# A change to a kernel

A Trainium2 kernel in raw Bass. Each change is traced through the code before it is run; then its result is given, and at the end why.

## The inputs

From the reference program:

~~~python
kernel_name = 'mk_prb_d2_jaxref_r8_0c3c84'
~~~

The reference program's inputs, by name, type and shape:

~~~text
L0_attn_x: float32 [8, 512, 128]
L0_attn_Q: float32 [64, 128, 16]
L0_attn_K: float32 [64, 128, 16]
L0_attn_V: float32 [64, 128, 16]
L0_attn_W: float32 [128, 64, 16]
L0_ffn_router_weight: float32 [32, 128]
L0_ffn_e_score_bias: float32 [32]
L0_ffn_gate_up_proj: float32 [32, 128, 128]
L0_ffn_down_proj: float32 [32, 128, 64]
L0_ffn_shared_gate_w: float32 [128, 128]
L0_ffn_shared_up_w: float32 [128, 128]
L0_ffn_shared_down_w: float32 [128, 128]
L1_attn_norm_w: float32 [128]
L1_attn_Wq: float32 [128, 128]
L1_attn_Wk: float32 [128, 64]
L1_attn_Wv: float32 [128, 64]
L1_attn_Wo: float32 [128, 128]
L1_attn_gate: float32 []
L1_attn_log_temperature: float32 []
L1_ffn_qweights: int32 [6, 128, 128]
L1_ffn_scales: float32 [6, 128, 8]
L1_ffn_biases: float32 [6, 128]
L1_ffn_lora_a: float32 [6, 32, 128]
L1_ffn_lora_b: float32 [6, 128, 32]
L1_ffn_ln_gamma: float32 [3, 128]
L1_ffn_ln_beta: float32 [3, 128]
~~~

## The kernel

This version passes the check below. Parts that the changes do not touch are left out, as marked.

~~~python
from contextlib import ExitStack
import concourse.bass as bass
from concourse import mybir
F32 = mybir.dt.float32
F32R = mybir.dt.float32r
BF16 = mybir.dt.bfloat16
I32 = mybir.dt.int32
U32 = mybir.dt.uint32
ACT = mybir.ActivationFunctionType
ALU = mybir.AluOpType
AX = mybir.AxisListType.X
P = 128
B, T, D = 8, 512, 128
TILES = T // P
H0, DQ = 16, 64
PAIRS = H0 // 2
E, I, TOPK = 32, 64, 6
# ... lines 18 to 20 left out
R, GROUP, NLIN = 32, 16, 6
# ... lines 22 to 32 left out
ROUNDS0 = B * PAIRS
TT = B * TILES
# ... lines 35 to 45 left out
ROUNDS1 = B * 2
# ... lines 47 to 53 left out
class Chain:
    def __init__(self, eng, sem, base):
        self.eng, self.sem, self.base, self.n = eng, sem, base, 0
    def step(self, ins):
        ins.then_inc(self.sem, 1)
        self.n += 1
        self.eng.wait_ge(self.sem, self.base + self.n)
        return self
def build(nc, a, out_dram):
    with ExitStack() as ctx:
        def sb(name, shape, dt=F32):
            return ctx.enter_context(nc.sbuf_tensor(name, shape, dt))
        def sem(name):
            return ctx.enter_context(nc.semaphore(name))
        x_all = sb("x_all", [P, B, TILES, D])
        v_all = sb("v_all", [P, TILES, H0 * DQ])
        with ExitStack() as first:
            wqkv_hi = first.enter_context(nc.sbuf_tensor("wqkv_hi", [P, 3, PAIRS, P], F32R))
            with ExitStack() as raw:
                wqkv_raw = raw.enter_context(nc.sbuf_tensor("wqkv_raw", [P, 3, PAIRS, P], F32))
            wqkv_lo = first.enter_context(nc.sbuf_tensor("wqkv_lo", [P, 3, PAIRS, P], F32R))
        pt1 = sb("pt1", [P, 2, TILES, TILES, P])
        wqkv_rest = sb("wqkv_rest", [P, 2 * 3 * PAIRS * P - 2 * TILES * TILES * P])
        down = sb("down", [P, UNITS, D])
        w_out0 = sb("w_out0", [P, PAIRS, D])
        rw_raw = sb("rw_raw", [P, E])
        rw_hi = sb("rw_hi", [P, E], F32R)
        rw_lo = sb("rw_lo", [P, E], F32R)
        ebias = sb("ebias", [P, E])
        wqkv1 = sb("wqkv1", [P, QKV1])
        norm_w = sb("norm_w", [P, 1])
        wo1 = sb("wo1", [P, D])
        gate1 = sb("gate1", [P, 1])
        temp1 = sb("temp1", [P, 2])
        lin = sb("lin", [P, NLIN, D])
        bias_col = sb("bias_col", [P, NLIN])
        bias_bf = sb("bias_bf", [P, NLIN, D], BF16)
        bias_on = sb("bias_on", [P, P], BF16)
        ln_g = sb("ln_g", [P, BLOCKS])
        ln_b = sb("ln_b", [P, BLOCKS])
        ident = sb("ident", [P, P])
        later0 = sb("later0", [P, P // DQ, P], BF16)
        later1 = sb("later1", [P, P // HD1, P], BF16)
        hide0 = sb("hide0", [P, DQ], BF16)
        hide1 = sb("hide1", [P, HD1], BF16)
        mhalf = sb("mhalf", [P, TT])
        stats = sb("stats", [P, TT, 6])
        mv = sb("mv", [P, TT, 2])
        var = sb("var", [P, TT])
        rstd = sb("rstd", [P, TT])
        xn = sb("xn", [P, TILES, D])
        spread = xn
        xt_hi = sb("xt_hi", [P, 2, T], F32R)
        xt_lo = sb("xt_lo", [P, 2, T], F32R)
        qk_hi = sb("qk_hi", [P, 2, 2, T], F32R)
        qk_lo = sb("qk_lo", [P, 2, 2, T], F32R)
        mneg = sb("mneg", [P, 2 * TILES])
        rsum = sb("rsum", [P, 2, 2 * TILES])
        rinv0 = sb("rinv0", [P, PAIRS * 2 * TILES])
        rinv1 = sb("rinv1", [P, H1 * TILES])
        probs = sb("probs", [P, 2 * HALF])
        rrow = sb("rrow", [P, RROWS, T])
        pt = sb("pt", [P, 2, TILES, TILES, P])
        yt = sb("yt", [P, PAIRS, T])
        rl, rexp, comb = (sb(n, [P, TILES, E]) for n in ("rl", "rexp", "comb"))
        comb_et = rexp[:, :, :].rearrange("p t e -> p (t e)").rearrange("p (e t) -> p t e", t=TILES)
        combt = comb[:, :, :].rearrange("p t e -> p (t e)")
        rinv0_rows = rl[0:PAIRS * 2 * TILES, :, :].rearrange("p t e -> p (t e)")
        corr, left = (sb(n, [P, TILES, E + 2]) for n in ("corr", "left"))
        route_sum = sb("route_sum", [P, 2, TILES])
        crow = sb("crow", [P, CROWS, T])
        sg = sb("sg", [P, 2, T])
        hm = sb("hm", [P, 2, T])
        rsmall = sb("rsmall", [P, 2, TT])
# ... lines 128 to 133 stand in the diff
        with ExitStack() as first:
            gu_hi = first.enter_context(nc.sbuf_tensor("gu_hi", [P, UNITS, 2 * P], F32R))
            with ExitStack() as raw:
                gu_raw = raw.enter_context(nc.sbuf_tensor("gu_raw", [P, UNITS, 2 * P], F32))
            gu_lo = first.enter_context(nc.sbuf_tensor("gu_lo", [P, UNITS, 2 * P], F32R))
        room0 = sb("room0", [P, UNITS * 2 * P])
        room1 = sb("room1", [P, UNITS * 2 * P])
        mv_b = mv[:, :, :].rearrange("p (b t) s -> p b t s", t=TILES)
        rstd_b = rstd[:, :].rearrange("p (b t) -> p b t", t=TILES)
        flat_pt = pt[:, :, :, :, :].rearrange("p h j t q -> p (h j t q)")
        flat_yt = yt[:, :, :].rearrange("p n t -> p (n t)")
        qw = probs[:, 0:NLIN * D].rearrange("p (n d) -> p n d", n=NLIN).bitcast(I32)
        qs, bias_raw = (probs[:, k * NLIN * D:(k + 1) * NLIN * D].rearrange("p (n d) -> p n d", n=NLIN) for k in (1, 2))
        la, lb = (flat_pt[0:R, k * NLIN * D:(k + 1) * NLIN * D].rearrange("p (n d) -> p n d", n=NLIN) for k in (0, 1))
        lora = flat_pt[:, 2 * NLIN * D:3 * NLIN * D]
        room = [v_all[:, :, :].rearrange("p t n -> p (t n)"), room0[:, :], room1[:, :], flat_yt]
        def rows(v):
            return v.rearrange("p (t n) -> p t n", t=TILES)
        xn1 = [rows(room[g][:, 0:T]) for g in range(G)]
        ht = [room[g][:, T:2 * T] for g in range(G)]
        gt = [room[g][:, 2 * T:3 * T] for g in range(G)]
        zn = [rows(room[g][:, 3 * T:4 * T]) for g in range(G)]
        qkv1 = [rows(room[g][:, 4 * T:6 * T]) for g in range(G)]
        kn1 = [rows(room[g][:, 6 * T:7 * T]) for g in range(G)]
        y1t = [room[g][:, 7 * T:8 * T] for g in range(G)]
        QK = (H1 + KV1) * HD1
        sq1 = [rows(room[g][:, 6 * T:6 * T + TILES * QK]) for g in range(G)]
        psum = ctx.enter_context(nc.psum_tensor("psum", [P, 8, 512], F32))
        bank = [psum[:, i, :] for i in range(8)]
        TURN_BANK = [4, 5, 4, 5, 4]
        SUMS = bank[5]
        ACC = bank[7]
        UNIT_BANKS = [bank[0:2], bank[2:4]]
        def qk_banks(n):
            return (bank[4], bank[5]) if n < ROUNDS0 and n % PAIRS == 0 else (bank[6], bank[7])
        def rows1_bank(g):
            return bank[4] if g == G - 1 else bank[7]
        x_loaded = [sem(f"x_loaded{i}") for i in range(B)]
        wqkv_loaded = [sem(f"wqkv_loaded{i}") for i in range(3)]
# ... lines 173 to 178 stand in the diff
        ident_ready = sem("ident_ready")
        mask_ready = sem("mask_ready")
        pool_setup = sem("pool_setup")
        wqkv_hi_ready = sem("wqkv_hi_ready")
        wqkv_lo_ready = sem("wqkv_lo_ready")
        rw_hi_ready = sem("rw_hi_ready")
        rw_lo_ready = sem("rw_lo_ready")
        gu_hi_ready = sem("gu_hi_ready")
        gu_lo_ready = sem("gu_lo_ready")
        act_setup = sem("act_setup")
        lora_done = sem("lora_done")
        lora_taken = sem("lora_taken")
        lin_ready = sem("lin_ready")
        dve_chain = sem("dve_chain")
        var_ready = sem("var_ready")
        rstd_ready = sem("rstd_ready")
        row_ready = sem("row_ready")
        tr_done = sem("tr_done")
        xt_hi_ready = sem("xt_hi_ready")
        xt_lo_ready = sem("xt_lo_ready")
        logits_done = sem("logits_done")
        logits_taken = sem("logits_taken")
        rl_ready = sem("rl_ready")
        rexp_done = sem("rexp_done")
        comb_ready = sem("comb_ready")
        combt_done = sem("combt_done")
        combt_ready = sem("combt_ready")
        combt_stored = sem("combt_stored")
        crow_loaded = [sem(f"crow_loaded{i}") for i in range(CROWS)]
        qk_done = sem("qk_done")
        qk_hi_ready = sem("qk_hi_ready")
        qk_lo_ready = sem("qk_lo_ready")
        v_done = sem("v_done")
        v_taken = sem("v_taken")
        scored = sem("scored")
        max_ready = sem("max_ready")
        exp_done = sem("exp_done")
        rinv_ready = sem("rinv_ready")
        turned = sem("turned")
        pt_ready = sem("pt_ready")
        pt4_ready = sem("pt4_ready")
        spread_ready = sem("spread_ready")
        sums_turned = sem("sums_turned")
        rrow_ready = sem("rrow_ready")
        rinv0_turned = sem("rinv0_turned")
        rinv0_copied = sem("rinv0_copied")
        rinv0_stored = sem("rinv0_stored")
        rrow0_loaded = [sem(f"rrow0_loaded{i}") for i in range(RROWS)]
        y_divided = sem("y_divided")
        y_done = sem("y_done")
        y_ready = sem("y_ready")
        gu_done = sem("gu_done")
        silu_done = sem("silu_done")
        su_done = sem("su_done")
        hm_ready = sem("hm_ready")
        down_done = sem("down_done")
        acc_done = sem("acc_done")
        x1_ready = sem("x1_ready")
        rows_done = sem("rows_done")
        rows_ready = sem("rows_ready")
        x1_var_ready = sem("x1_var_ready")
        x1_rstd_ready = sem("x1_rstd_ready")
        row1_ready, tr1_done, ht_ready, xr_ready = ([sem(f"{n}{g}") for g in range(G)] for n in ("row1_ready", "tr1_done", "ht_ready", "xr_ready"))
        qkv1_done = sem("qkv1_done")
        qkv1_ready = sem("qkv1_ready")
        ss1_ready = sem("ss1_ready")
        rn1_ready = sem("rn1_ready")
        qkn_ready = sem("qkn_ready")
        lin_done = sem("lin_done")
        var1_ready = sem("var1_ready")
        nmr_ready = sem("nmr_ready")
        zn_ready = sem("zn_ready")
        znt_done = sem("znt_done")
        gt_ready = sem("gt_ready")
        f_done = sem("f_done")
        h_ready = sem("h_ready")
        ffn_done = sem("ffn_done")
        ffn_ready = sem("ffn_ready")
        stored = sem("stored")
        sums = nc.dram_tensor("sums", (B, PAIRS, 2, TILES * P), F32).ap()
        weights = nc.dram_tensor("weights", (B, E, TILES * P), F32).ap()
        def max_count(n, c):
            return n * NCH + ([1, 2, 3] if n < ROUNDS0 and n % PAIRS == 0 else [1, 3, 2])[c]
        exp_count = max_count
        def turn_count(n, s):
            return n * TURNS + [1, 2, 5, 4, 3][s]
        def turned_rows(n):
            return pt1 if n >= ROUNDS0 and n % 2 else pt
        block = ctx.enter_context(nc.Block())
# ... lines 268 to 273 stand in the diff
        GU_PIECES = [slice(0, 5), slice(5, 9), slice(9, 13), slice(13, UNITS)]
        WQKV_PIECES = [(slice(0, 2), slice(0, 1)), (slice(2, 3), slice(0, PAIRS)), (slice(0, 2), slice(1, PAIRS))]
        late_loads = [
            (down[:, :, :], a["down"]), (w_out0[:, :, :], a["w_out0"]),
            (wqkv1[:, :], a["wqkv1"]), (norm_w[:, :], a["norm_w"]), (wo1[:, :], a["wo1"]),
            (gate1[:, :], a["gate1"].partition_broadcast(P)), (temp1[:, 0:1], a["temp1"].partition_broadcast(P)),
            (bias_col[:, :], a["bias_col"]), (ln_g[:, :], a["ln_g"]), (ln_b[:, :], a["ln_b"]),
        ]
        W_LOADS = 16 * len(late_loads)
        w1_loads = [(qw, a["qw"]), (la, a["la"]), (lb, a["lb"]), (bias_raw, a["bias_row"].partition_broadcast(P))]
        w1_loads += [(qs[g * GROUP:(g + 1) * GROUP, :, :], a["qs"][g, :, :].partition_broadcast(GROUP)) for g in range(D // GROUP)]
        W1_LOADS = 16 * len(w1_loads)
        @block.sync
        def _(sp):
            def load_x(b):
                sp.dma_start(x_all[:, b, :, :], x_v[b, :, :, :]).then_inc(x_loaded[b], 16)
            wqkv_v = a["wqkv"].rearrange("p (a b n) -> p a b n", a=3, n=P)
            load_x(0)
            for i, (ab, pairs) in enumerate(WQKV_PIECES):
                sp.dma_start(wqkv_raw[:, ab, pairs, :], wqkv_v[:, ab, pairs, :]).then_inc(wqkv_loaded[i], 16)
                if i == 0:
                    sp.dma_start(rw_raw[:, :], a["router"]).then_inc(router_loaded, 16)
                    sp.dma_start(ebias[:, :], a["ebias"].partition_broadcast(P)).then_inc(router_loaded, 16)
# ... lines 297 to 304 stand in the diff
                sp.wait_ge(combt_stored, 16 * (b + 1))
            def spread_weights(b, u):
                m = b * (UNITS - 1) + u - 1
                if m >= CROWS:
                    sp.wait_ge(hm_ready, m - CROWS + 1)
                for h in range(2):
                    sp.dma_start(crow[h * I:(h + 1) * I, m % CROWS, :],
                                 weights[b, 2 * (u - 1) + h, :].partition_broadcast(I)).then_inc(crow_loaded[m % CROWS], 16)
            def store_sums(b):
                sp.wait_ge(rinv0_copied, b + 1)
                sp.dma_start(sums[b, :, :, :].rearrange("p h (t q) -> (p h t) q", q=P), rinv0_rows).then_inc(rinv0_stored, 16)
            def spread_sums0(b, p):
                n = b * PAIRS + p
                if n >= RROWS:
                    sp.wait_ge(y_divided, n - RROWS + 1)
                for h in range(2):
                    sp.dma_start(rrow[h * DQ:(h + 1) * DQ, p % RROWS, :], sums[b, p, h, :].partition_broadcast(DQ)).then_inc(rrow0_loaded[p % RROWS], 16)
            for b in range(B):
                store_weights(b)
                for u in range(1, 1 + CROWS):
                    spread_weights(b, u)
                store_sums(b)
                spread_weights(b, 1 + CROWS)
                sp.wait_ge(rinv0_stored, 16 * (b + 1))
                for p in range(RROWS):
                    spread_sums0(b, p)
                for u in range(2, UNITS):
                    if u + CROWS < UNITS:
                        spread_weights(b, u + CROWS)
                    if RROWS <= u - SUMS_AFTER + RROWS < PAIRS:
                        spread_sums0(b, u - SUMS_AFTER + RROWS)
                    if b == 0:
                        sp.wait_ge(y_done, PAIRS)
# ... lines 338 to 346 stand in the diff
            pool.memset(mhalf[:, :], -0.5).then_inc(pool_setup, 1)
            setup.n += 1
            setup.step(pool.memset(ident[:, :], 0.0))
            pool.affine_select(out=ident[:, :], in_=ident[:, :], compare_op=ALU.not_equal, fill=1.0, base=0,
                               pattern=[[-1, P]], channel_multiplier=1).then_inc(ident_ready, 1)
            def inv_sqrt0(b):
                s = slice(b * TILES, (b + 1) * TILES)
                pool.wait_ge(var_ready, b + 1)
                pool.tensor_tensor(rstd[:, s], var[:, s], mhalf[:, s], ALU.pow).then_inc(rstd_ready, 1)
            def causal_pieces(later, hide, k):
                for h in range(P // k):
                    rows_h = slice(h * k, (h + 1) * k)
                    setup.step(pool.affine_select(out=later[rows_h, :, :], in_=later[rows_h, :, :], compare_op=ALU.is_ge, fill=1.0,
                                                  base=0, pattern=[[-k, P // k], [1, P]], channel_multiplier=-1))
                    setup.step(pool.affine_select(out=hide[rows_h, :], in_=hide[rows_h, :], compare_op=ALU.not_equal, fill=NEG,
                                                  base=0, pattern=[[-1, k]], channel_multiplier=1))
            setup.step(pool.memset(later0[:, :, :], 0.0))
            setup.step(pool.memset(hide0[:, :], 0.0))
# ... lines 365 to 370 stand in the diff
                    pool.wait_ge(sums_turned, n)
                heads = rinv1[:, :].rearrange("p (h t) -> p t h", h=H1)
                pool.tensor_copy(spread[:, :, :].rearrange("p t (h m) -> p t h m", h=H1),
                                 heads.unsqueeze(3).to_broadcast([P, TILES, H1, HD1])).then_inc(spread_ready, 1)
            def divide_batch(b):
                for p in range(PAIRS):
                    n = b * PAIRS + p
                    pool.wait_ge(rrow0_loaded[n % RROWS], 32 * (n // RROWS + 1))
                    pool.wait_ge(y_ready, n + 1)
                    pool.tensor_tensor(yt[:, p, :], yt[:, p, :], rrow[:, p % RROWS, :], ALU.mult).then_inc(y_divided, 1)
            def split_gu(k):
# ... lines 382 to 387 stand in the diff
                setup.step(pool.memset(bias_on[:, :], 0.0))
                for part in range(3):
                    setup.step(pool.memset(bias_on[32 * part:32 * part + 1, :], 1.0))
                setup.step(pool.memset(later1[:, :, :], 0.0))
                setup.step(pool.memset(hide1[:, :], 0.0))
                causal_pieces(later1, hide1, HD1)
                pool.wait_ge(w1_loaded, W1_LOADS)
                for part in range(3):
                    rest = slice(32 * part, 32 * part + 32) if part else slice(0, P)
                    for k in range(part):
                        if k:
                            setup.step(pool.tensor_copy(bias_bf[rest, :, :], bias_raw[rest, :, :]))
                        setup.step(pool.tensor_tensor(bias_raw[rest, :, :], bias_raw[rest, :, :], bias_bf[rest, :, :], ALU.subtract))
                    setup.step(pool.tensor_copy(bias_bf[rest, :, :], bias_raw[rest, :, :]))
                setup.step(pool.tensor_copy(lin[:, :, :], qw))
                setup.step(pool.tensor_scalar(lin[:, :, :], lin[:, :, :], 1.0 / 7.5, -1.0, ALU.mult, ALU.add))
                setup.step(pool.tensor_tensor(lin[:, :, :], lin[:, :, :], qs, ALU.mult))
                pool.wait_ge(lora_taken, 2)
                pool.tensor_tensor(lin[:, :, :].rearrange("p i o -> p (i o)"), lin[:, :, :].rearrange("p i o -> p (i o)"), lora,
                                   ALU.add).then_inc(lin_ready, 1)
            def inv_sqrt1(b):
                s = slice(b * TILES, (b + 1) * TILES)
                pool.wait_ge(x1_var_ready, b + 1)
                setup.step(pool.tensor_tensor(rstd[:, s], var[:, s], mhalf[:, s], ALU.pow))
                pool.tensor_tensor(nmr[:, s], nmean[:, s], rstd[:, s], ALU.mult)
                setup.step(pool.tensor_tensor(rsmall[:, 1, s], rstd[:, s], rstd[:, s], ALU.mult))
                setup.step(pool.tensor_tensor(rsmall[:, 1, s], rsmall[:, 1, s], mv[:, s, 1], ALU.mult))
                setup.step(pool.tensor_scalar(rsmall[:, 1, s], rsmall[:, 1, s], EPS_RMS, None, ALU.add))
                pool.tensor_tensor(rsmall[:, 0, s], rsmall[:, 1, s], mhalf[:, s], ALU.pow).then_inc(x1_rstd_ready, 1)
            for b in range(B):
                if b < B - 1:
                    inv_sqrt0(b + 1)
                divide_batch(b)
                if b == 0:
                    second_layer_weights()
# ... lines 423 to 428 stand in the diff
                    s = slice((n0 + g) * TILES, (n0 + g + 1) * TILES)
                    pool.wait_ge(var1_ready, (q * BLOCKS + k) * G + g + 1)
                    setup.step(pool.tensor_tensor(rstd[:, s], var[:, s], mhalf[:, s], ALU.pow))
                    pool.tensor_tensor(nmr[:, s], nmean[:, s], rstd[:, s], ALU.mult).then_inc(nmr_ready, 1)
                def add_rows1(g):
                    pool.wait_ge(tr1_done[g], q + 1)
                    pool.tensor_tensor(xn1[g], xn1[g], x_all[:, n0 + g, :, :], ALU.add).then_inc(xr_ready[g], 1)
                def inv_norms(g, half):
                    c = slice(half * TILES // 2 * (H1 + KV1), (half + 1) * TILES // 2 * (H1 + KV1))
                    pool.wait_ge(ss1_ready, n0 + g + 1)
                    pool.tensor_tensor(rn1[:, g, c], ss1[:, g, c], mhalf[:, 0:TILES // 2 * (H1 + KV1)], ALU.pow).then_inc(rn1_ready, 1)
                def norm_qk(g):
                    pool.wait_ge(rn1_ready, 2 * (n0 + g) + 2)
                    rn = rn1[:, g, :].rearrange("p (t h) -> p t h", t=TILES)
                    setup.step(pool.tensor_tensor(rn[:, :, 0:H1], rn[:, :, 0:H1], temp1[:, 1:2].unsqueeze(1).to_broadcast([P, TILES, H1]), ALU.mult))
                    qv = qkv1[g][:, :, 0:H1 * HD1].rearrange("p t (h d) -> p t h d", d=HD1)
                    kv = qkv1[g][:, :, H1 * HD1:QK].rearrange("p t (h d) -> p t h d", d=HD1)
                    pool.tensor_tensor(qv, qv, rn[:, :, 0:H1].unsqueeze(3).to_broadcast([P, TILES, H1, HD1]), ALU.mult)
                    kn_v = kn1[g].rearrange("p t (h r d) -> p t h r d", r=H1 // KV1, d=HD1)
                    for r in range(H1 // KV1):
                        last = pool.tensor_tensor(kn_v[:, :, :, r, :], kv,
                                                  rn[:, :, H1:H1 + KV1].unsqueeze(3).to_broadcast([P, TILES, KV1, HD1]), ALU.mult)
                    last.then_inc(qkn_ready, 1)
                add_rows1(1)
                add_rows1(2)
                inv_sqrt(0, 0)
                inv_sqrt(0, 1)
                inv_sqrt(0, 2)
                inv_norms(0, 0)
                inv_sqrt(0, 3)
                inv_norms(0, 1)
                add_rows1(3)
                inv_sqrt(1, 0)
                norm_qk(0)
                inv_sqrt(1, 1)
                add_rows1(0)
                inv_sqrt(1, 2)
                inv_sqrt(1, 3)
                inv_norms(1, 0)
                inv_sqrt(2, 0)
                inv_sqrt(2, 1)
                inv_norms(1, 1)
                inv_sqrt(2, 2)
                inv_sqrt(2, 3)
                norm_qk(1)
                for g in range(2, G):
                    inv_norms(g, 0)
                    inv_norms(g, 1)
                    norm_qk(g)
                for g in range(G):
                    spread_sums1(n0 + g)
# ... lines 480 to 485 stand in the diff
                act.activation(table_out[:, :], mhalf[:, 0:1], func)
            act.wait_ge(pool_setup, 1)
            load_table(ACT.Exp)
            for i, (ab, pairs) in enumerate(WQKV_PIECES):
                act.wait_ge(wqkv_loaded[i], 16)
                act.activation(wqkv_hi[:, ab, pairs, :], wqkv_raw[:, ab, pairs, :], ACT.Copy).then_inc(wqkv_hi_ready, 1)
                if i == 0:
                    act.wait_ge(router_loaded, 32)
                    act.activation(rw_hi[:, :], rw_raw[:, :], ACT.Copy).then_inc(rw_hi_ready, 1)
                    act.wait_ge(tr_done, 1)
                    act.activation(xt_hi[:, 0, :], bank[4], ACT.Copy).then_inc(xt_hi_ready, 1)
            def split_gu(k):
                u = GU_PIECES[k]
                act.wait_ge(gu_loaded, 16)
                act.activation(gu_hi[:, u, :], gu_raw[:, u, :], ACT.Copy).then_inc(gu_hi_ready, 1)
            def second_layer_weights():
                act.wait_ge(w_loaded, W_LOADS)
                act.activation(wqkv1[:, :], wqkv1[:, :], ACT.Copy, scale=norm_w[:, 0:1])
                act.activation(wo1[:, :], wo1[:, :], ACT.Copy, scale=gate1[:, 0:1]).then_inc(act_setup, 1)
                act.wait_ge(lora_done, 1)
                act.activation(lora[:, 0:512], bank[4], ACT.Copy).then_inc(lora_taken, 1)
                act.activation(lora[:, 512:NLIN * D], bank[5][:, 0:NLIN * D - 512], ACT.Copy).then_inc(lora_taken, 1)
            def router_exps(b):
                act.wait_ge(rl_ready, b + 1)
                act.activation(rexp[:, :, :], rl[:, :, :], ACT.Exp).then_inc(rexp_done, 1)
            def copy_xt(b):
                act.wait_ge(tr_done, b + 1)
                act.activation(xt_hi[:, b % 2, :], bank[4], ACT.Copy).then_inc(xt_hi_ready, 1)
            def exps(rnd, c):
                act.wait_ge(max_ready, max_count(rnd, c))
                for t in CHUNKS[c]:
                    for h in range(2):
                        w, o, s = P * (t + 1), SCORE_COL[t], slice(h * TILES + t, h * TILES + t + 1)
                        last = act.activation(probs[:, h * HALF + PROB[t]:h * HALF + PROB[t] + w], bank[SCORE_BANK[c] + h][:, o:o + w],
                                              ACT.Exp, bias=mneg[:, s], accum_out=rsum[:, rnd % 2, s])
                last.then_inc(exp_done, 1)
            def take_values(b, fills):
                for f in fills:
                    t, half = f // VHALVES, f % VHALVES
                    act.wait_ge(v_done, b * FILLS + f + 1)
                    act.activation(v_all[:, t, half * 512:(half + 1) * 512], bank[4 + f % 2], ACT.Copy).then_inc(v_taken, 1)
            def round_q(n, scale):
                act.wait_ge(qk_done, n * 2 + 1)
                act.activation(qk_hi[:, n % 2, 0, :], qk_banks(n)[0], ACT.Copy, scale=scale).then_inc(qk_hi_ready, 1)
            def round_k(n):
                act.wait_ge(qk_done, n * 2 + 2)
                act.activation(qk_hi[:, n % 2, 1, :], qk_banks(n)[1], ACT.Copy).then_inc(qk_hi_ready, 1)
            def take_tile1(rnd):
                act.wait_ge(turned, turn_count(rnd, 4))
                act.activation(turned_rows(rnd)[:, :, 0:2, 1, :], bank[TURN_BANK[4]].rearrange("p (h j q) -> p h j q", h=2, q=P), ACT.Copy).then_inc(pt4_ready, 1)
            def take_sums1(n):
                act.wait_ge(sums_turned, n + 1)
                act.wait_ge(y_divided, ROUNDS0 + n)
                act.activation(rrow[:, 0, :], SUMS, ACT.Copy).then_inc(rrow_ready, 1)
            def take_sums0(b):
                act.wait_ge(rinv0_turned, b + 1)
                act.activation(rinv0_rows, SUMS[0:PAIRS * 2 * TILES, 0:P], ACT.Copy).then_inc(rinv0_copied, 1)
            def copy_y(n):
                act.wait_ge(y_done, n + 1)
                act.activation(yt[:, n % PAIRS, :], bank[6], ACT.Copy).then_inc(y_ready, 1)
            def silu(n, u):
                act.wait_ge(gu_done, n + 1)
                if u >= 3:
                    act.wait_ge(hm_ready, n // UNITS * (UNITS - 1) + u - 2)
                act.activation(sg[:, u % 2, :], UNIT_BANKS[u % 2][0], ACT.Silu).then_inc(silu_done, 1)
            def copy_combt(b):
                act.wait_ge(combt_done, b + 1)
                act.activation(combt, bank[7][:, 0:P], ACT.Copy).then_inc(combt_ready, 1)
            def first_layer(b):
                router_exps(b)
                if b == 1:
# ... lines 557 to 583 left out
                for u in range(UNITS):
                    silu(b * UNITS + u, u)
                    if b == B - 1 and u == ROWS_AFTER:
# ... lines 587 to 591 left out
                    if b < B - 1:
# ... lines 593 to 601 left out
            def norm_rows1(n0, g):
                act.wait_ge(x1_rstd_ready, n0 + g + 1)
                for t in range(TILES):
                    k = (n0 + g) * TILES + t
                    last = act.activation(xn1[g][:, t, :], x_all[:, n0 + g, t, :], ACT.Identity, scale=rstd[:, k:k + 1], bias=nmr[:, k:k + 1])
# ... lines 607 to 610 left out
            for b in range(B):
                first_layer(b)
            act.wait_ge(gu_done, B * UNITS)
# ... lines 614 to 616 left out
            for q in range(GROUPS):
# ... lines 618 to 631 left out
                    for t in range(TILES):
                        c = (n0 + g) * TILES + t
                        last = act.activation(zn[g][:, t, :], rows(bank[g])[:, t, :], ACT.Identity, scale=rstd[:, c:c + 1], bias=nmr[:, c:c + 1])
                    last.then_inc(zn_ready, 1)
                def gelu(k, g):
                    act.wait_ge(znt_done, (q * BLOCKS + k) * G + g + 1)
                    act.activation(gt[g], bank[4 + g % 2], ACT.Gelu, scale=ln_g[:, k:k + 1], bias=ln_b[:, k:k + 1]).then_inc(gt_ready, 1)
                take_ht(0)
                take_ht(2)
                take_ht(1)
                take_qkv1(0)
                norm(0, 0)
                take_ht(3)
                norm(0, 1)
                gelu(0, 0)
                norm(0, 2)
                gelu(0, 1)
                take_qkv1(1)
                norm(0, 3)
                gelu(0, 2)
                take_qkv1(2)
                gelu(0, 3)
                norm(1, 0)
                take_qkv1(3)
                gelu(1, 0)
                norm(1, 1)
                gelu(1, 1)
                round_q(ROUNDS0 + n0, 1.0)
                norm(1, 2)
                norm(1, 3)
                gelu(1, 2)
                gelu(1, 3)
                round_k(ROUNDS0 + n0)
                norm(2, 0)
                norm(2, 1)
                gelu(2, 0)
                gelu(2, 1)
                norm(2, 2)
                norm(2, 3)
                gelu(2, 2)
                gelu(2, 3)
                load_table(ACT.Exp)
                def copy_y1(g):
                    act.wait_ge(y_done, ROUNDS0 + n0 + g + 1)
                    act.activation(y1t[g], bank[6], ACT.Copy).then_inc(y_ready, 1)
                for r in range(2 * G + 1):
                    n, g, first = ROUNDS0 + n0 * 2 + r, r // 2, r % 2 == 0
                    if r == 0:
                        exps(n, 0)
                    if first and g + 1 < G:
                        round_q(ROUNDS0 + n0 + g + 1, 1.0)
                    if r:
                        take_tile1(n - 1)
                    if 0 < r < 2 * G:
                        exps(n, 0)
                    if first and g + 1 < G:
                        round_k(ROUNDS0 + n0 + g + 1)
                    if r < 2 * G:
                        exps(n, 2)
                    if first and g:
                        take_sums1(n0 + g - 1)
                        copy_y1(g - 1)
                    if r < 2 * G:
                        exps(n, 1)
                    if q + 1 < GROUPS and r >= 2 * G - 1:
                        act.wait_ge(rows_ready, n0 + r - 2 * G + 2)
                        norm_rows1(n0 + G, r - 2 * G + 1)
                if q + 1 < GROUPS:
                    act.wait_ge(rows_ready, n0 + G - 1)
                    norm_rows1(n0 + G, G - 2)
                load_table(ACT.Gelu)
        @block.vector
# ... lines 704 to 710 stand in the diff
            def variances0(b):
                s = slice(b * TILES, (b + 1) * TILES)
                for t in range(TILES):
                    last = dve.bn_aggr(mv[:, b * TILES + t, :], stats[:, b * TILES + t, :])
                chain.step(last)
                dve.tensor_scalar(var[:, s], mv[:, s, 1], EPS, None, ALU.add).then_inc(var_ready, 1)
            def norm_rows(b, dst):
                dve.wait_ge(rstd_ready, b + 1)
                for t in range(TILES):
                    last = dve.tensor_scalar(dst[:, t, :], x_all[:, b, t, :], mv_b[:, b, t, 0:1], rstd_b[:, b, t:t + 1],
                                             ALU.subtract, ALU.mult)
                last.then_inc(row_ready, 1)
            def split_xt(b):
                dve.wait_ge(xt_hi_ready, b + 1)
                dve.tensor_tensor(xt_lo[:, b % 2, :], bank[4], xt_hi[:, b % 2, :].bitcast(F32), ALU.subtract).then_inc(xt_lo_ready, 1)
            def split_wqkv(i):
                ab, pairs = WQKV_PIECES[i]
                dve.wait_ge(wqkv_hi_ready, i + 1)
                dve.tensor_tensor(wqkv_lo[:, ab, pairs, :], wqkv_raw[:, ab, pairs, :], wqkv_hi[:, ab, pairs, :].bitcast(F32),
                                  ALU.subtract).then_inc(wqkv_lo_ready, 1)
            def over_experts(v):
                return v.unsqueeze(2).to_broadcast([P, TILES, E])
            sm, ri = route_sum[:, 0, :], route_sum[:, 1, :]
            chosen = corr[:, :, 0:E]
            def take_logits(b):
                lg = bank[5][:, 0:TILES * E].rearrange("p (t e) -> p t e", e=E)
                dve.wait_ge(logits_done, b + 1)
                chain.step(dve.tensor_reduce(sm, lg, AX, ALU.max, negate=True))
                if b:
                    dve.wait_ge(rinv0_stored, 16 * b)
                dve.tensor_tensor(rl[:, :, :], lg, over_experts(sm), ALU.add).then_inc(rl_ready, 1)
            def route_probabilities(b):
                dve.wait_ge(rexp_done, b + 1)
                chain.step(dve.tensor_reduce(sm, rexp[:, :, :], AX, ALU.add))
                chain.step(dve.reciprocal(ri, sm))
                chain.step(dve.tensor_tensor(rl[:, :, :], rexp[:, :, :], over_experts(ri), ALU.mult))
                chain.step(dve.tensor_tensor(chosen, rl[:, :, :], ebias[:, :].unsqueeze(1).to_broadcast([P, TILES, E]), ALU.add))
            def route_top():
                for t in range(TILES):
                    last = dve.max(top8[:, t, :], corr[:, t, 0:E])
                chain.step(last)
                chain.step(dve.memset(top8[:, :, TOPK:8], GONE))
            def route_mark():
                dve.wait_ge(mask_ready, 1)
                for t in range(TILES):
                    last = dve.match_replace(left[:, t, :], top8[:, t, :], corr[:, t, :], TAKEN)
                chain.step(last)
            def route_weights(b):
                if b:
                    dve.wait_ge(combt_stored, 16 * b)
                chain.step(dve.tensor_tensor(comb[:, :, :], left[:, :, 0:E], chosen, ALU.not_equal))
                chain.step(dve.tensor_tensor(comb[:, :, :], comb[:, :, :], rl[:, :, :], ALU.mult))
                chain.step(dve.tensor_reduce(sm, comb[:, :, :], AX, ALU.add))
                chain.step(dve.tensor_scalar(sm, sm, NORM_MIN, None, ALU.max))
            def route_divide():
                chain.step(dve.reciprocal(ri, sm))
                dve.tensor_tensor(comb_et, comb[:, :, :], over_experts(ri), ALU.mult).then_inc(comb_ready, 1)
            def route(b, p):
                if p == 1:
                    route_probabilities(b)
                if p == 2:
                    route_top()
                if p == 3:
                    route_mark()
                if p == 4:
                    route_weights(b)
                if p == 5:
                    route_divide()
                if p == 6 and b < B - 1:
                    stats0(b + 1)
                if p == 7 and b < B - 1:
                    variances0(b + 1)
# ... lines 783 to 832 left out
            def add_rows(b):
                dve.wait_ge(acc_done, b + 1)
                x = x_all[:, b, :, :].rearrange("p t d -> p (t d)")
# ... lines 836 to 839 left out
            def first_layer(b):
# ... lines 841 to 864 left out
                for u in range(UNITS):
# ... lines 866 to 870 left out
                    if b < B - 1:
                        if u == NORM_AFTER:
                            norm_rows(b + 1, xn)
                    if b and u == STATS1_AFTER:
                        row_stats(b - 1, x_all[:, b - 1, :, :], x1_var_ready)
                    if b < B - 1:
# ... lines 877 to 893 left out
            def norm_rows1(n0, g):
                dve.wait_ge(x1_rstd_ready, n0 + g + 1)
                for t in range(TILES):
                    k = (n0 + g) * TILES + t
                    last = dve.tensor_scalar(xn1[g][:, t, :], x_all[:, n0 + g, t, :], mv[:, k, 0:1], rstd[:, k:k + 1], ALU.subtract, ALU.mult)
                last.then_inc(row1_ready[g], 1)
            for b in range(B):
                first_layer(b)
            dve.wait_ge(acc_done, B)
            norm_rows1(0, G - 1)
            add_rows(B - 1)
            dve.wait_ge(x1_ready, B)
            row_stats(B - 1, x_all[:, B - 1, :, :], x1_var_ready)
            for q in range(GROUPS):
# ... lines 908 to 924 left out
                if q:
                    dve.wait_ge(x1_var_ready, B)
                stats1(0, 0)
                if q:
                    last_rows()
                    dve.wait_ge(rows_ready, n0)
# ... lines 931 to 961 left out
                def add_attention(g, n0=n0):
                    dve.wait_ge(rows_done, n0 + g + 1)
                    dve.tensor_tensor(x_all[:, n0 + g, :, :].rearrange("p t d -> p (t d)"), rows1_bank(g), xn1[g].rearrange("p t d -> p (t d)"),
                                      ALU.add).then_inc(rows_ready, 1)
# ... lines 966 to 990 left out
        def _(pe):
# ... lines 992 to 1064 left out
            def weigh_values(Y, rnd, heads, m):
                pe.wait_ge(pt4_ready, rnd + 1)
                pe.wait_ge(pt_ready, (rnd + 1) * (TURNS - 1))
                for k in range(TILES):
                    first = max(k, 1)
                    for i, (rows_t, v) in enumerate(heads):
                        c = i * m
                        last = mm(Y[c:c + m, first * P:T], v(k), rows_t[:, k, first:TILES, :].rearrange("p t q -> p (t q)"),
# ... lines 1073 to 1176 left out
            def units(b):
# ... lines 1178 to 1188 left out
                for u in range(2, UNITS):
                    project_unit(b, u)
                    if b < B - 1:
# ... lines 1192 to 1216 left out
            for b in range(B):
# ... lines 1218 to 1225 left out
            unit_down(B - 1, UNITS - 2)
            unit_down(B - 1, UNITS - 1)
# ... lines 1228 to 1233 left out
            for q in range(GROUPS):
# ... lines 1235 to 1247 left out
                def project_qkv(g):
# ... lines 1249 to 1251 left out
                    elif q == 0:
                        pe.wait_ge(y_ready, ROUNDS0)
                        pe.wait_ge(x1_ready, B)
# ... lines 1255 to 1267 left out
                def turn_norm(k, g):
# ... lines 1269 to 1273 left out
                    elif q:
                        pe.wait_ge(rows_ready, n0)
# ... lines 1276 to 1352 left out
                for r in range(2 * G + 1):
# ... lines 1354 to 1366 left out
                    if first and 0 < g < G - 1:
                        if g > 1:
                            pe.wait_ge(rows_ready, n0 + g - 1)
# ... lines 1370 to 1391 left out
def kernel(**inputs):
# ... lines 1393 to 1401 left out
    shared = _np.concatenate([g["L0_ffn_shared_gate_w"], g["L0_ffn_shared_up_w"]], 0).T.reshape(D, 1, 2 * P)
    dn = g["L0_ffn_down_proj"].transpose(0, 2, 1).reshape(E // 2, P, D).transpose(1, 0, 2)
    shared_dn = g["L0_ffn_shared_down_w"].T.reshape(P, 1, D)
    lay = {
# ... lines 1406 to 1408 left out
        "router": g["L0_ffn_router_weight"].T,
# ... lines 1410 to 1421 left out
        "bias_col": g["L1_ffn_biases"].T,
        "bias_row": g["L1_ffn_biases"],
        "ln_g": g["L1_ffn_ln_gamma"].T,
        "ln_b": g["L1_ffn_ln_beta"].T,
# ... lines 1426 to 1432 left out
    out = nc.dram_tensor("out_rows", (B, T, D), F32, kind="ExternalOutput").ap()
# ... lines 1434 to 1436 left out
~~~

## The check

Each version is built for the chip and then run in the instruction-level simulator with its race detector on. The run must end, and the outputs must be finite and agree with the reference within bounds. A version can fail by a data race, a semaphore race, a deadlock, NaN or inf, wrong values, a read of memory that it has not written, or a refusal by the build. The simulator fills memory that was never written with NaN and refuses most reads of bytes that still belong to an earlier tile.

## Change 1, to the kernel above

~~~diff
--- before.py
+++ after.py
@@ -128,6 +128,7 @@
         top8 = sb("top8", [P, TILES, 8])
         table_out = sb("table_out", [P, 1])
         nmean = sb("nmean", [P, TT])
+        row_of = sb("row_of", [P, TT], I32)
         nmr = sb("nmr", [P, TT])
         ss1 = sb("ss1", [P, G, TILES * (H1 + KV1)])
         rn1 = sb("rn1", [P, G, TILES * (H1 + KV1)])
@@ -173,6 +174,8 @@
         router_loaded = sem("router_loaded")
         gu_loaded = sem("gu_loaded")
         w1_room = sem("w1_room")
+        rows_listed = sem("rows_listed")
+        listed = sem("listed")
         w1_loaded = sem("w1_loaded")
         w1_taken = sem("w1_taken")
         w_loaded = sem("w_loaded")
@@ -268,6 +271,7 @@
         x_v = a["x"].rearrange("b (t p) d -> b p t d", p=P)
         out_v = out_dram.rearrange("b (t p) d -> b p t d", p=P)
         GROUPS = B // G
+        GATHERED = 3
         NORM_AFTER, STATS1_AFTER, ROWS_AFTER, LOGITS_AFTER, QK_AFTER, V_AFTER = 1, 3, 5, 7, 9, 12
         SUMS_AFTER = 6
         LORA_AFTER = 11
@@ -297,8 +301,13 @@
             sp.dma_start(gu_raw[:, :, :], a["gu"]).then_inc(gu_loaded, 16)
             for dst, src in late_loads:
                 sp.dma_start(dst, src).then_inc(w_loaded, 16)
-            for b in range(1, B):
-                load_x(b)
+            sp.wait_ge(rows_listed, 1)
+            x_flat = a["x"].rearrange("b (t p) d -> (b t) p d", p=P)
+            for b in range(GATHERED + 1, B):
+                for t in range(TILES):
+                    k = b * TILES + t
+                    r = sp.value_load(row_of[0:1, k:k + 1], min_val=0, max_val=B * T - P)
+                    sp.dma_start(x_all[:, b, t, :], a["x"].rearrange("b t d -> (b t) d")[bass.ds(r, P), :]).then_inc(x_loaded[b], 16)
             def store_weights(b):
                 sp.wait_ge(combt_ready, b + 1)
                 sp.dma_start(weights[b, :, :].rearrange("e (t q) -> (e t) q", q=P), combt).then_inc(combt_stored, 16)
@@ -338,9 +347,10 @@
                         for dst, src in w1_loads[2 * (u - 2):2 * (u - 1)]:
                             sp.dma_start(dst, src).then_inc(w1_loaded, 16)
             for b in range(B):
-                sp.wait_ge(rows_ready, b + 1)
-                sp.dma_start(out_v[b, :, :, :], x_all[:, b, :, :]).then_inc(stored, 16)
-            sp.wait_ge(stored, 16 * B)
+                if b % 2:
+                    sp.wait_ge(rows_ready, b + 1)
+                    sp.dma_start(out_v[b, :, :, :], x_all[:, b, :, :]).then_inc(stored, 16)
+            sp.wait_ge(stored, 16 * B // 2 + 16 * TILES * B // 2)
         @block.gpsimd
         def _(pool):
             setup = Chain(pool, pool_setup, 0)
@@ -365,6 +375,7 @@
             inv_sqrt0(0)
             causal_pieces(later0, hide0, DQ)
             pool.memset(corr[:, :, E:E + 2], GONE).then_inc(mask_ready, 1)
+            pool.iota(row_of[:, :], [[P, TT]], base=0, channel_multiplier=1).then_inc(rows_listed, 1)
             def spread_sums1(n):
                 pool.wait_ge(rinv_ready, ROUNDS0 + 2 * n + 2)
                 if n:
@@ -382,6 +393,13 @@
                 u = GU_PIECES[k]
                 pool.wait_ge(gu_hi_ready, k + 1)
                 pool.tensor_tensor(gu_lo[:, u, :], gu_raw[:, u, :], gu_hi[:, u, :].bitcast(F32), ALU.subtract).then_inc(gu_lo_ready, 1)
+            pool.wait_ge(rows_listed, 1)
+            for b in range(1, GATHERED + 1):
+                for t in range(TILES):
+                    k = b * TILES + t
+                    pool.indirect_dma_start(x_all[:, b, t, :], None, a["x"].rearrange("b t d -> (b t) d"),
+                                            bass.IndirectOffsetOnAxis(row_of[:, k:k + 1], 0), engine_sem=listed).then_inc(x_loaded[b], 16)
+            pool.wait_ge(listed, GATHERED * TILES)
             for k in range(len(GU_PIECES)):
                 split_gu(k)
             def second_layer_weights():
@@ -423,6 +441,13 @@
                 else:
                     inv_sqrt1(b - 1)
             inv_sqrt1(B - 1)
+            def store_rows(b):
+                pool.wait_ge(rows_ready, b + 1)
+                for t in range(TILES):
+                    k = b * TILES + t
+                    pool.indirect_dma_start(out_dram.rearrange("b t d -> (b t) d"), bass.IndirectOffsetOnAxis(row_of[:, k:k + 1], 0),
+                                            x_all[:, b, t, :], None, engine_sem=listed).then_inc(stored, 16)
+                pool.wait_ge(listed, GATHERED * TILES + (b // 2 + 1) * TILES)
             for q in range(GROUPS):
                 n0 = q * G
                 def inv_sqrt(k, g):
@@ -480,6 +505,10 @@
                     pool.wait_ge(rrow_ready, n0 + g + 1)
                     pool.wait_ge(y_ready, ROUNDS0 + n0 + g + 1)
                     pool.tensor_tensor(y1t[g], y1t[g], rrow[:, 0, :], ALU.mult).then_inc(y_divided, 1)
+                    if g == 1:
+                        store_rows(n0)
+                    if g == 3:
+                        store_rows(n0 + 2)
         @block.scalar
         def _(act):
             def load_table(func):
@@ -704,7 +733,7 @@
         def _(dve):
             chain = Chain(dve, dve_chain, 0)
             def stats0(b):
-                dve.wait_ge(x_loaded[b], 16)
+                dve.wait_ge(x_loaded[b], 16 * TILES if b else 16)
                 for t in range(TILES):
                     last = dve.bn_stats(stats[:, b * TILES + t, :], x_all[:, b, t, :])
                 chain.step(last)
~~~

### Trace

1. The diff, hunk by hunk.
- New SBUF tensor `row_of` [P, TT] int32, TT = 8·4 = 32.
- New semaphores `rows_listed`, `listed`.
- `GATHERED = 3`.
- SP: `load_x(1..7)` removed. SP waits `rows_listed >= 1`, then loads batches 4..7 tile by tile at a register offset read from `row_of`, each +16 on `x_loaded[b]`.
- SP: stores only odd batches; the final wait on `stored` changes.
- Pool: `iota` into `row_of`, +1 on `rows_listed`.
- Pool: waits `rows_listed`, gathers batches 1..3 into `x_all` by indirect DMA, `engine_sem=listed`, +16 on `x_loaded[b]`, then waits `listed >= 12`.
- Pool: `store_rows(b)` scatters `x_all[:, b]` to `out_dram`, +16 on `stored`.
- Pool: `store_rows(n0)` at g == 1 and `store_rows(n0 + 2)` at g == 3.
- DVE: `stats0` waits 64 for b > 0, 16 for b = 0.

2. Contents of `row_of`. `iota(row_of, [[P, TT]], base=0, channel_multiplier=1)` gives `row_of[p, k] = 128k + p`. With `x_v = "b (t p) d -> b p t d"`, partition p of tile (b, t) holds flat row 512b + 128t + p = 128(4b + t) + p. That equals `row_of[p, k]` for k = 4b + t. k = 4 gives rows 512..639, k = 15 gives 1920..2047, k = 31 gives 3968..4095. All lie under 4096. The iota is the only writer and covers all 32 columns. Growth is 128 bytes a partition plus two semaphores; the SBUF total cannot be formed, because UNITS, HALF, RROWS, CROWS and G are defined in lines left out.

3. SP loads. `value_load(row_of[0:1, k])` reads 128k: k = 16 gives 2048, k = 23 gives 2944, k = 31 gives 3968 = B·T − P, inside `max_val`. Is the read ordered after the iota? `sp.wait_ge(rows_listed, 1)` precedes it, and the increment sits on the iota itself. Source [128, 128] matches `x_all[:, b, t, :]`. Sixteen values are loaded into registers; the Trainium skill does not say how many SP has. `x_flat` is unused.

4. Can SP's new wait close a cycle? The iota follows `inv_sqrt0(0)`, which waits `var_ready >= 1`. DVE gives that after `stats0(0)`, which needs `x_loaded[0] >= 16` from `load_x(0)`. SP issues `load_x(0)`, the wqkv pieces, router, gu and late loads before the wait. Nothing ahead of the iota needs a later SP instruction. SP's `store_weights(0)` comes afterwards, merely later in time.

5. Pool gathers. Twelve indirect DMAs, issued from GpSimd, which the Trainium skill, "DMA: Bandwidth & Descriptors", names as the engine for indirect transfers. The index columns are read after `pool.wait_ge(rows_listed, 1)`. This wait matters: the Trainium skill, "GPSIMD Engine Reference", states that consecutive Pool instructions do not order the Q7 cores against each other. It is present. `x_all[:, 1..3]` has no earlier writer or reader. Dtypes are fp32 on both sides, indices int32.

6. `x_loaded` counts. For b = 1..7 four DMAs each add 16, total 64, and `stats0` waits `16 * TILES` = 64. Could a partial count pass? Only the full 64 meets the wait, and the four DMAs write disjoint tiles. For b = 0 one DMA gives 16. Each batch has its own semaphore. `norm_rows(b)` reads `x_all[:, b]` after `rstd_ready >= b + 1`, which follows `var_ready`, which follows `stats0(b)`. No other wait on `x_loaded` appears in the printed lines. The removed `load_x` loop held no waits.

7. `listed` counts. The waits read as one increment per indirect DMA; the Trainium skill does not say what `engine_sem` does. On that reading the gathers give 12 and the wait is `GATHERED * TILES` = 12. The calls use n0 and n0 + 2 at g = 1 and 3, and `add_rows1(3)` shows g reaching 3, so G = 4 and GROUPS = 2. The stores are b = 0, 2, 4, 6, with waits 12 + (b//2 + 1)·4 = 16, 20, 24, 28. The totals issued by then are 16, 20, 24, 28. Each wait equals everything issued so far, and no later increment is issued before the wait passes, so one set of increments meets each.

8. Scatter reads of `x_all`. `store_rows(b)` waits `rows_ready >= b + 1`. `add_attention(g)` writes `x_all[:, n0 + g]` and carries `.then_inc(rows_ready, 1)`; count b + 1 therefore marks batch b written, the same value SP uses for odd b. After that write the printed code only reads that batch. Indices within one DMA are 128k + p, all distinct, which satisfies the DMA page's warning on repeated scatter destinations. Even batches write rows 0..511, 1024..1535, 2048..2559, 3072..3583; SP writes the odd ones. All 4096 rows are written exactly once.

9. Can Pool's new blocking wait on `rows_ready` deadlock? At g = 1, q = 0, Pool has just issued the multiply of `y1t[1]` (+1 `y_divided`) and waits `rows_ready >= 1`. That needs `add_attention(0)`, which waits `rows_done >= 1`, the output projection of batch 0, which by data flow needs `y1t[0]` divided at g = 0. Pool did that one trip earlier. On ACT, `copy_y1(1)` stands at r = 4 and `take_sums1(n0 + 2)` at r = 6; the latter needs `spread_sums1(n0 + 2)`, which Pool issues after `store_rows(0)`. A cycle needs PE to place batch 0's projection behind the sums turn of batch 2. The printed PE line `if g > 1: pe.wait_ge(rows_ready, n0 + g - 1)` at first and g = 2 (r = 4) waits `rows_ready >= 1`, so batch 0's rows are finished by round r = 4, ahead of the r = 6 work. At g = 3, Pool waits `rows_ready >= 3`, which needs `y1t[2]`, divided at g = 2; Pool has issued all its work of this group, including `y1t[3]`. ACT itself waits `rows_ready >= n0 + G - 1` = 3 at the end of group 0, before `norm_rows1(n0 + G, G - 2)`, and DVE's `add_attention(2)` must lie ahead of that. For q = 1: waits 5 and 7, and no Pool compute follows the second. PE's placement of the projections is in lines left out. The printed waits form no cycle.

10. Final count. `16 * B // 2 + 16 * TILES * B // 2` = 64 + 256 = 320. Increments: SP 4·16 = 64, Pool 4 batches·4 tiles·16 = 256, total 320. `stored` is raised from two queues, but its single wait is the full total, so no subset meets it. SP's waits on `rows_ready` are 2, 4, 6, 8, all reached. The Pool scatters are covered by SP's last wait before the kernel ends.

11. Neighbours on Pool. The iota follows the `corr` memset and touches other bytes. `split_gu` follows the gathers and keeps its `gu_hi_ready` wait. After `store_rows(2)` comes `add_rows1(1)` of group 1, reading `x_all[:, 5]`, disjoint from the batches being scattered. `row_of` is never rewritten, so later index reads have no writer to race.

12. Weighing. Indices, semaphore totals and orderings all agree. Left open are the meaning of `engine_sem`, SP's register budget, SBUF headroom and the omitted PE lines, none of which shows a fault in print. The riskiest new access is the scatter's read of `x_all[:, b]`, closed by `pool.wait_ge(rows_ready, b + 1)`; next is the read of `row_of`, closed by the two `rows_listed` waits. The version is expected to pass.

Verdict before the run: it passes the check (chance of passing: 66 in 100).

### Result

The version failed with a data race.

~~~text
RaceCondition: Serialization hazard (Pool instruction with Q7 core 2 reading SBUF partitions 32-47 then Pool instruction with Q7 core 0 reading SBUF partitions 32-47): the earlier instruction completes at semaphore $102 >= 64 and engine Pool has only waited for $102 >= 0 when the current instruction issues; two Q7 cores both reading, or both writing, the same 16 SBUF partitions at the same time can corrupt data and hang the Pool engine (seen on trn2 hardware). Make the Pool engine wait for the earlier instruction's completion before it issues the current one.
Earlier instruction:
I-1003 :  PL DMACopy out=[dt.float32@x_all_set+1408:[[4096, 128], [1, 128]]] in=[dt.float32@in_x_set:[[128, 4096], [1, 128]], dt.int32@row_of_set+11:[[32, 128], [1, 1]], R[Pool_last_index_1001]] queue=qPoolDynamic mode=Copy oob_is_err=True cce_op=AluOpType.bypass single_packet=False ant_dge_precooked=False  update:S[x_loaded2]+=16 update:S[listed]++1
Current instruction:
I-1071 :  PL TensorScalarAffineSelect out=[dt.bfloat16@later1_set+16384:[[512, 32], [1, 512]]] in=[R[Pool_val_1065353216_1072], dt.bfloat16@later1_set+16384:[[512, 32], [1, 512]]] base=0 pattern=[[-32, 4], [1, 128]] channel_multiplier=-1 compare_op=AluOpType.is_ge fill_value=nan  update:S[pool_setup]++1
~~~

## Trying a fix

The earlier instruction is batch 2's last gather: `row_of_set+11` is k = 11. Its updates are `x_loaded2` +16 and `listed` +1. The 64 for $102 fits `x_loaded2`, four times 16; `listed` is only 8 there. The current instruction is `causal_pieces(later1, hide1, HD1)` at start partition 32, so Q7 core 0 reads partitions 32-47, which core 2 reads for the gather's indices. The added `pool.wait_ge(listed, GATHERED * TILES)` does not count that completion. `inv_sqrt0(1)` covers batch 1 through DVE, but nothing before `second_layer_weights()` covers batches 2 and 3. Pool must wait for 64 on each gathered batch's semaphore. Directly after the gathers, one loop protects every later offset-start instruction. After `store_rows`, printed Pool compute starts at partition 0, so the scatters need no such wait.

~~~diff
--- before.py
+++ after.py
@@ -401,4 +401,6 @@
                                             bass.IndirectOffsetOnAxis(row_of[:, k:k + 1], 0), engine_sem=listed).then_inc(x_loaded[b], 16)
             pool.wait_ge(listed, GATHERED * TILES)
+            for b in range(1, GATHERED + 1):
+                pool.wait_ge(x_loaded[b], 16 * TILES)
             for k in range(len(GU_PIECES)):
                 split_gu(k)
~~~

Each wait asks for the full 64 of four gathers already issued, so Pool knows that all twelve index reads have ended before any instruction starts at partition 32, 64 or 96. The gathers depend on nothing later, so no cycle arises, and DVE's own wait is unchanged. The remaining risk lies in code not yet reached: the scatters into `out_dram` share that tensor with SP's stores, and the detector might treat their data-dependent rows as overlapping. Chance of passing: 75 in 100.

The patched version stopped with an error in the simulator.

~~~text
RuntimeError: Attempt to update semaphore #217 stored but it's being used by a software dma
~~~

### A second try, on top of the first

The run shows no `x_loaded2` race any more: the first cause held, and another fault that it hid now shows. The message names semaphore #217, `stored`, but prints no instruction. Change 1 gives `stored` two kinds of updater: the scatters in `store_rows`, issued from GpSimd as software DMAs, and SP's `sp.dma_start(out_v[b, :, :, :], ...)` for odd b. The line that set it off is the scatter's `.then_inc(stored, 16)`. Trace step 10 saw the two queues but weighed only the total of 320. A repair can give each kind its own semaphore and let SP wait for both totals: 4·16 = 64 from its own stores and 4·4·16 = 256 from the scatters. The gathers show no such mixing: `x_loaded[1]` to `x_loaded[3]` are raised by Pool alone, the others by SP alone.

~~~diff
--- before.py
+++ after.py
@@ -177,4 +177,5 @@
         rows_listed = sem("rows_listed")
         listed = sem("listed")
+        scattered = sem("scattered")
         w1_loaded = sem("w1_loaded")
         w1_taken = sem("w1_taken")
@@ -351,5 +352,6 @@
                     sp.wait_ge(rows_ready, b + 1)
                     sp.dma_start(out_v[b, :, :, :], x_all[:, b, :, :]).then_inc(stored, 16)
-            sp.wait_ge(stored, 16 * B // 2 + 16 * TILES * B // 2)
+            sp.wait_ge(stored, 16 * B // 2)
+            sp.wait_ge(scattered, 16 * TILES * B // 2)
         @block.gpsimd
         def _(pool):
@@ -449,5 +451,5 @@
                     k = b * TILES + t
                     pool.indirect_dma_start(out_dram.rearrange("b t d -> (b t) d"), bass.IndirectOffsetOnAxis(row_of[:, k:k + 1], 0),
-                                            x_all[:, b, t, :], None, engine_sem=listed).then_inc(stored, 16)
+                                            x_all[:, b, t, :], None, engine_sem=listed).then_inc(scattered, 16)
                 pool.wait_ge(listed, GATHERED * TILES + (b // 2 + 1) * TILES)
             for q in range(GROUPS):
~~~

After the patch SP alone raises `stored` to 64 and Pool alone raises `scattered` to 256, so no semaphore is shared between the two kinds of DMA, and both final waits are full totals. One more semaphore is used; with `stored` at 217 it should fit under 256. What remains is the detector's view of the scatters: their rows are disjoint from SP's, yet a view of the whole of `out_dram` as written would report an overlap. Chance of passing: 77 in 100.

The patched version passed the check.

The run confirms both patches together; the version was not run on a chip. They cure both faults and keep the gathers and scatters. The loop stands before `split_gu`, so `split_gu` no longer overlaps the gathers; waiting just before `causal_pieces(later1, hide1, HD1)` would do, untested. The first forecast's "before any instruction starts at partition 32, 64 or 96" is too wide: `causal_pieces(later0, hide0, DQ)` starts at 64 before the gathers. The second try's "The line that set it off is the scatter's `.then_inc(stored, 16)`" goes beyond the message, which names no instruction: its wording makes the software DMA the holder of `stored` and another update the refused one, which fits SP's store.

## Why change 1 failed

By the message's rule, two Q7 cores must not both read, or both write, the same 16 partitions at once, whatever the tensors. Before the change, `setup.step` ordered the `causal_pieces` lines and printed Pool code issued no DMA. That hazard is real on trn2.

The second rule is the simulator's, as its message and the passing patch are read here: a semaphore in use by a software DMA may not be updated by another kind of updater, however well the total adds up.

The trace in hindsight. Step 7 left the meaning of `engine_sem` open, then checked only that the `listed` totals add up. They do: 12, then 16, 20, 24, 28. It never asked whether that wait marks the gathers as complete, and step 12 dismissed the point. Step 12's "Indices, semaphore totals and orderings all agree" is false for the orderings.

Step 11 closed with "`row_of` is never rewritten, so later index reads have no writer to race", as if only a writer could conflict. Between the gathers and the scatters it looked only at `split_gu` and never visited `second_layer_weights`.

The printed code showed both halves. In the failing version Pool never waits on `x_loaded[b]`. After the gathers it reads at shifted start partitions: `rows_h = slice(h * k, (h + 1) * k)` in `causal_pieces` and `rest = slice(32 * part, 32 * part + 32)`. Following Pool's waits up to that call gives `var_ready >= 2`, which reaches batch 1 but not batch 2. `divide_batch(0)` also waits on `y_ready` and `rrow0_loaded`, whose chains run partly through left-out lines; for batch 2 the message's `$102 >= 0` settles that they do not help, and for batch 3 it rests on those lines.

Step 10 noticed that `stored` is raised from two queues and cleared it by its total. The sum of 320 is right, but it did not ask whether a software DMA and an SP DMA may share a semaphore; the patched version gives each its own. The index and `x_loaded` arithmetic of steps 2 and 6 recounts correctly.

To carry over. When a change adds indirect DMAs on the Pool queue, list the later Pool instructions that read SBUF from a non-zero start partition. Check that Pool has waited, directly or through a chain, for each DMA's full completion count before them, and not only for an `engine_sem` count. Check also that no semaphore in use by those DMAs is updated by another kind of instruction, such as a DMA from SP.
